# A change to a kernel

A Trainium2 kernel in Tile for eight cores. Each change is traced through the code before it is run; then its result is given, and at the end why.

## The inputs

From the reference program:

~~~python
kernel_name = 'mk_xattn_seq_d1_seqx_r4_9772ff'
~~~

The reference program's inputs, by name, type and shape, before any split over the cores:

~~~text
x: bfloat16 [16, 256, 256]
ctx_768: bfloat16 [16, 256, 192]
L0_xattn_ln1_g: bfloat16 [256]
L0_xattn_ln1_b: bfloat16 [256]
L0_xattn_ln2_g: bfloat16 [256]
L0_xattn_ln2_b: bfloat16 [256]
L0_xattn_ln3_g: bfloat16 [256]
L0_xattn_ln3_b: bfloat16 [256]
L0_xattn_sa_wq: bfloat16 [256, 1024]
L0_xattn_sa_wk: bfloat16 [256, 1024]
L0_xattn_sa_wv: bfloat16 [256, 1024]
L0_xattn_sa_wo: bfloat16 [1024, 256]
L0_xattn_sa_bo: bfloat16 [256]
L0_xattn_ca_wq: bfloat16 [256, 1024]
L0_xattn_ca_wk: bfloat16 [192, 1024]
L0_xattn_ca_wv: bfloat16 [192, 1024]
L0_xattn_ca_wo: bfloat16 [1024, 256]
L0_xattn_ca_bo: bfloat16 [256]
L0_xattn_ff_w1: bfloat16 [256, 2048]
L0_xattn_ff_b1: bfloat16 [2048]
L0_xattn_ff_w2: bfloat16 [1024, 256]
L0_xattn_ff_b2: bfloat16 [256]
~~~

## The kernel

This version passes the check below.

~~~python
from concourse import mybir
import concourse.bass as bass
from concourse.masks import make_identity
BF = mybir.dt.bfloat16
F32 = mybir.dt.float32
ALU = mybir.AluOpType
ACT = mybir.ActivationFunctionType
CORES = ("core_a", "core_b", "hbm")
P = 128
NB = 2
H = 16
EPS = 1e-5
def input_shard_spec():
    return {"x": (CORES, None, None), "ctx_768": (CORES, None, None)}
def kernel(tc, ins, outs):
    nc = tc.nc
    out = outs[0]
    g = lambda n: ins["L0_xattn_" + n]
    with (
        tc.sbuf_pool(name="const", bufs=1) as cst,
        tc.sbuf_pool(name="work", bufs=2) as wk,
        tc.psum_pool(name="psS", bufs=2) as psS,
        tc.psum_pool(name="psO", bufs=2) as psO,
        tc.psum_pool(name="psP", bufs=2) as psP,
    ):
        x = ins["x"]
        xt = []
        for b in range(NB):
            t = cst.tile([P, 2, 256], BF, name=f"x{b}")
            nc.sync.dma_start(out=t[:], in_=x[b].rearrange("(p j) d -> p j d", j=2))
            xt.append(t)
        vecs = cst.tile([28, 128], BF, name="vecs")
        r = 0
        for n in ("ln1_g", "ln1_b", "ln2_g", "ln2_b", "ln3_g", "ln3_b"):
            nc.scalar.dma_start(out=vecs[r : r + 2, :], in_=g(n)[:].rearrange("(c p) -> c p", p=128))
            r += 2
        nc.scalar.dma_start(out=vecs[12:28, :], in_=g("ff_b1")[:].rearrange("(c p) -> c p", p=128))
        def loadw(name, k, c, n):
            t = cst.tile([k, c, n], BF, name=name)
            nc.sync.dma_start(out=t[:], in_=g(name)[:, :].rearrange("(c k) n -> k c n", k=k))
            return t
        sa_wq = loadw("sa_wq", 128, 2, 1024)
        sa_wk = loadw("sa_wk", 128, 2, 1024)
        sa_wv = loadw("sa_wv", 128, 2, 1024)
        ct = []
        for b in range(NB):
            t = cst.tile([P, 2, 192], BF, name=f"c{b}")
            nc.sync.dma_start(out=t[:], in_=ins["ctx_768"][b].rearrange("(p j) d -> p j d", j=2))
            ct.append(t)
        ca_wk = loadw("ca_wk", 96, 2, 1024)
        ca_wv = loadw("ca_wv", 96, 2, 1024)
        sa_wo = loadw("sa_wo", 128, 8, 256)
        ca_wq = loadw("ca_wq", 128, 2, 1024)
        ca_wo = loadw("ca_wo", 128, 8, 256)
        ff_w1 = loadw("ff_w1", 128, 2, 2048)
        ff_w2 = loadw("ff_w2", 128, 8, 256)
        bias = {}
        for n in ("sa_bo", "ca_bo", "ff_b2"):
            t = cst.tile([P, 256], BF, name=n)
            nc.gpsimd.dma_start(out=t[:], in_=g(n)[:].unsqueeze(0).broadcast_to([P, 256]))
            bias[n] = t
        ident = cst.tile([P, P], BF, name="ident")
        make_identity(nc, ident[:])
        mhalf = cst.tile([P, 2], F32, name="mhalf")
        nc.gpsimd.memset(mhalf[:], -0.5)
        pv = psP.tile([P, 28], BF, name="pv", tag="pp")
        nc.tensor.transpose(pv[:], vecs[:], ident[:28, :28])
        vc = cst.tile([P, 28], F32, name="vc")
        nc.vector.tensor_copy(vc[:], pv[:])
        lng = lambda i, c: vc[:, 4 * i + c : 4 * i + c + 1]
        lnb = lambda i, c: vc[:, 4 * i + 2 + c : 4 * i + 3 + c]
        def layernorm_T(i, xin):
            st = wk.tile([P, 2, 6], F32, name="st")
            mv = wk.tile([P, 2, 2], F32, name="mv")
            for j in range(2):
                nc.vector.bn_stats(st[:, j, :], xin[:, j, :])
                nc.vector.bn_aggr(mv[:, j, :], st[:, j, :])
            ve = wk.tile([P, 2], F32, name="ve")
            nc.gpsimd.tensor_scalar(ve[:], mv[:, :, 1], EPS, None, ALU.add)
            rs = wk.tile([P, 2], F32, name="rs")
            nc.gpsimd.tensor_tensor(rs[:], ve[:], mhalf[:], ALU.pow)
            z = wk.tile([P, 2, 256], BF, name="z")
            pt = psP.tile([P, 2, 256], BF, name="pt", tag="pp")
            for j in range(2):
                nc.vector.tensor_scalar(z[:, j, :], xin[:, j, :], mv[:, j, 0:1], rs[:, j : j + 1], ALU.subtract, ALU.mult)
                for c in range(2):
                    nc.tensor.transpose(pt[:, c, j * 128 : (j + 1) * 128], z[:, j, c * 128 : (c + 1) * 128], ident[:])
            hT = wk.tile([P, 2, 256], BF, name="hT")
            for c in range(2):
                nc.vector.tensor_scalar(hT[:, c, :], pt[:, c, :], lng(i, c), lnb(i, c), ALU.mult, ALU.add)
            return hT
        evi = [0]
        def evac(o, i):
            evi[0] += 1
            if evi[0] % 3 == 0:
                nc.scalar.copy(o, i)
            else:
                nc.vector.tensor_copy(o, i)
        def projT(w, hT, name):
            o = wk.tile([P, 8, 256], BF, name=name)
            for m2 in range(4):
                ps = psP.tile([P, 2, 256], F32, name="ps", tag="pp")
                for mm in range(2):
                    m = m2 * 2 + mm
                    for c in range(2):
                        nc.tensor.matmul(ps[:, mm, :], w[:, c, m * 128 : (m + 1) * 128], hT[:, c, :], start=c == 0, stop=c == 1)
                evac(o[:, m2 * 2 : m2 * 2 + 2, :], ps[:])
            return o
        def projV(w, hT, name):
            o = wk.tile([P, 2, H, 65], BF, name=name)
            nc.gpsimd.memset(o[:, :, :, 64:65], 1.0)
            for kt in range(2):
                for hf in range(2):
                    ps = psP.tile([P, 8, 64], F32, name="ps", tag="pp")
                    for c in range(2):
                        nc.tensor.matmul(ps[:], hT[:, c, kt * 128 : (kt + 1) * 128], w[:, c, hf * 512 : (hf + 1) * 512], start=c == 0, stop=c == 1)
                    evac(o[:, kt, hf * 8 : (hf + 1) * 8, 0:64], ps[:])
            return o
        def attention(qT, kT, v):
            oT = wk.tile([P, 8, 256], BF, name="oT")
            for hp in range(8):
                s = psS.tile([P, 2, 2, 256], F32, name="s")
                for kt in range(2):
                    for j in range(2):
                        r = slice(64 * j, 64 * j + 64)
                        nc.tensor.matmul(s[:, j, kt, :], kT[r, hp, kt * 128 : (kt + 1) * 128], qT[r, hp, :], start=True, stop=True)
                p = wk.tile([P, 2, 2, 256], BF, name="p", bufs=3)
                nc.scalar.activation(p[:], s[:], ACT.Exp, scale=0.125)
                o = psO.tile([P, 2, 2, 65], F32, name="o")
                for qt in range(2):
                    for j in range(2):
                        for kt in range(2):
                            nc.tensor.matmul(o[:, qt, j, :], p[:, j, kt, qt * 128 : (qt + 1) * 128], v[:, kt, 2 * hp + j, :], start=kt == 0, stop=kt == 1)
                rec = wk.tile([P, 2, 2, 1], F32, name="rec")
                nc.vector.reciprocal(rec[:], o[:, :, :, 64:65])
                on = wk.tile([P, 2, 2, 64], BF, name="on", bufs=3)
                nc.vector.tensor_tensor(on[:], o[:, :, :, 0:64], rec[:].broadcast_to([P, 2, 2, 64]), ALU.mult)
                pt = psP.tile([P, 2, 128], BF, name="pt2", tag="pp")
                for qt in range(2):
                    nc.tensor.transpose(pt[:, qt, :], on[:, qt].rearrange("p a b -> p (a b)"), ident[:])
                nc.vector.tensor_copy(oT[:, hp, :], pt[:].rearrange("p a b -> p (a b)"))
            return oT
        def outproj(oT, w, res, name):
            ps = psP.tile([P, 2, 256], F32, name="ps", tag="pp")
            for qt in range(2):
                for c in range(8):
                    nc.tensor.matmul(ps[:, qt, :], oT[:, c, qt * 128 : (qt + 1) * 128], w[:, c, :], start=c == 0, stop=c == 7)
            o = wk.tile([P, 2, 256], F32, name=name)
            nc.vector.tensor_tensor(o[:], ps[:], res[:], ALU.add)
            return o
        def addbias(xin, b, name):
            o = wk.tile([P, 2, 256], F32, name=name)
            nc.gpsimd.tensor_tensor(o[:], xin[:], b[:].unsqueeze(1).broadcast_to([P, 2, 256]), ALU.add)
            return o
        def transpose_ctx(b):
            cT = wk.tile([96, 2, 256], BF, name="cT")
            pt = psP.tile([96, 2, 256], BF, name="pt", tag="pp")
            for j in range(2):
                for c in range(2):
                    nc.tensor.transpose(pt[:, c, j * 128 : (j + 1) * 128], ct[b][:, j, c * 96 : (c + 1) * 96], ident[:])
            nc.vector.tensor_copy(cT[:], pt[:])
            return cT
        fin = cst.tile([P, 4, 256], BF, name="fin")
        hT = [layernorm_T(0, xt[b]) for b in range(NB)]
        xb = [addbias(xt[b], bias["sa_bo"], "xb") for b in range(NB)]
        q = [None] * 2
        k = [None] * 2
        v = [None] * 2
        k2 = [None] * 2
        v2 = [None] * 2
        x1 = [None] * 2
        for b in range(NB):
            q[b] = projT(sa_wq, hT[b], "q")
            k[b] = projT(sa_wk, hT[b], "k")
            v[b] = projV(sa_wv, hT[b], "v")
        for b in range(NB):
            oT = attention(q[b], k[b], v[b])
            cT = transpose_ctx(b)
            k2[b] = projT(ca_wk, cT, "k2")
            v2[b] = projV(ca_wv, cT, "v2")
            x1[b] = outproj(oT, sa_wo, xb[b], "x1")
        for b in range(NB):
            h2 = layernorm_T(1, x1[b])
            xb1 = addbias(x1[b], bias["ca_bo"], "xb")
            q2 = projT(ca_wq, h2, "q")
            oT = attention(q2, k2[b], v2[b])
            x2 = outproj(oT, ca_wo, xb1, "x2")
            h3 = layernorm_T(2, x2)
            xb2 = addbias(x2, bias["ff_b2"], "xb")
            u = wk.tile([P, 8, 256], BF, name="u")
            for m in range(8):
                ps = psP.tile([P, 2, 256], F32, name="ps", tag="pp")
                for t in range(2):
                    mm = m + 8 * t
                    for c in range(2):
                        nc.tensor.matmul(ps[:, t, :], ff_w1[:, c, mm * 128 : (mm + 1) * 128], h3[:, c, :], start=c == 0, stop=c == 1)
                ge = wk.tile([P, 256], BF, name="ge")
                nc.scalar.activation(ge[:], ps[:, 1, :], ACT.Gelu, bias=vc[:, 20 + m : 21 + m])
                nc.vector.scalar_tensor_tensor(u[:, m, :], ps[:, 0, :], vc[:, 12 + m : 13 + m], ge[:], ALU.add, ALU.mult)
            ps = psP.tile([P, 2, 256], F32, name="ps", tag="pp")
            for qt in range(2):
                for c in range(8):
                    nc.tensor.matmul(ps[:, qt, :], u[:, c, qt * 128 : (qt + 1) * 128], ff_w2[:, c, :], start=c == 0, stop=c == 7)
            nc.vector.tensor_tensor(fin[:, 2 * b : 2 * b + 2, :], ps[:], xb2[:], ALU.add)
        every = cst.tile([P, 8, 1024], BF, name="every")
        with tc.collective(replica_groups=[list(range(8))], shared_outs=[every[:]], sems=1) as cc:
            (recv,) = cc.sems
            inc = cc.remote_dma_broadcast_einops(every[:], fin[:].rearrange("p a b -> p (a b)"), remote_sem=recv, repeat="R p f -> S p R f")
            cc.wait_inc(recv, inc, acquire=[every[:]])
        for b in range(NB):
            nc.sync.dma_start(
                out=out[:, :, :].rearrange("(r b) (p j) d -> b p r (j d)", b=2, j=2)[b],
                in_=every[:, :, b * 512 : (b + 1) * 512],
            )
~~~

## The check

Each version is built for the chip and then run in the instruction-level simulator with its race detector on. The run must end, and the outputs must be finite and agree with the reference within bounds. A version can fail by a data race, a semaphore race, a deadlock, NaN or inf, wrong values, a read of memory that it has not written, or a refusal by the build. The simulator fills memory that was never written with NaN and refuses most reads of bytes that still belong to an earlier tile. Tile gives a tile its slot at its first write; tiles of one tag take their slots in the order in which the code first writes them, while other ready work may be reordered; a deadlock over slots is found when the kernel is built.

## Change 1, to the kernel above

~~~diff
--- before.py
+++ after.py
@@ -10,205 +10,325 @@
 NB = 2
 H = 16
 EPS = 1e-5
+NWARM = 10
 def input_shard_spec():
     return {"x": (CORES, None, None), "ctx_768": (CORES, None, None)}
 def kernel(tc, ins, outs):
     nc = tc.nc
-    out = outs[0]
-    g = lambda n: ins["L0_xattn_" + n]
     with (
         tc.sbuf_pool(name="const", bufs=1) as cst,
         tc.sbuf_pool(name="work", bufs=2) as wk,
         tc.psum_pool(name="psS", bufs=2) as psS,
-        tc.psum_pool(name="psO", bufs=2) as psO,
+        tc.psum_pool(name="psO", bufs=1) as psO,
         tc.psum_pool(name="psP", bufs=2) as psP,
+        tc.manual_schedule(engines={mybir.EngineType.PE}),
     ):
-        x = ins["x"]
-        xt = []
+        emit(tc, nc, ins, outs[0], cst, wk, psS, psO, psP)
+def emit(tc, nc, ins, out, cst, wk, psS, psO, psP):
+    g = lambda n: ins["L0_xattn_" + n]
+    x = ins["x"]
+    vec1 = cst.tile([4, 128], BF, name="vec1")
+    vec2 = cst.tile([24, 128], BF, name="vec2")
+    def loadv(t, r, n, k):
+        nc.scalar.dma_start(out=t[r : r + k, :], in_=g(n)[:].rearrange("(c p) -> c p", p=128))
+    xt = [cst.tile([P, 2, 256], BF, name=f"x{b}") for b in range(NB)]
+    ct = [cst.tile([P, 2, 192], BF, name=f"c{b}") for b in range(NB)]
+    def loadx(b):
+        nc.sync.dma_start(out=xt[b][:], in_=x[b].rearrange("(p j) d -> p j d", j=2))
+    def loadc(b):
+        nc.sync.dma_start(out=ct[b][:], in_=ins["ctx_768"][b].rearrange("(p j) d -> p j d", j=2))
+    def loadw(name, k, c, n):
+        t = cst.tile([k, c, n], BF, name=name)
+        nc.sync.dma_start(out=t[:], in_=g(name)[:, :].rearrange("(c k) n -> k c n", k=k))
+        return t
+    loadx(0)
+    loadv(vec1, 0, "ln1_g", 2)
+    loadv(vec1, 2, "ln1_b", 2)
+    sa_wq = loadw("sa_wq", 128, 2, 1024)
+    sa_wk = loadw("sa_wk", 128, 2, 1024)
+    sa_wv = loadw("sa_wv", 128, 2, 1024)
+    loadx(1)
+    for i, n in enumerate(("ln2_g", "ln2_b", "ln3_g", "ln3_b")):
+        loadv(vec2, 2 * i, n, 2)
+    loadv(vec2, 8, "ff_b1", 16)
+    sa_wo = loadw("sa_wo", 128, 8, 256)
+    loadc(0)
+    loadc(1)
+    ca_wk = loadw("ca_wk", 96, 2, 1024)
+    ca_wv = loadw("ca_wv", 96, 2, 1024)
+    ca_wq = loadw("ca_wq", 128, 2, 1024)
+    ca_wo = loadw("ca_wo", 128, 8, 256)
+    ff_w1 = loadw("ff_w1", 128, 2, 2048)
+    ff_w2 = loadw("ff_w2", 128, 8, 256)
+    ident = cst.tile([P, P], BF, name="ident")
+    make_identity(nc, ident[:])
+    mhalf = cst.tile([P, 2], F32, name="mhalf")
+    nc.gpsimd.memset(mhalf[:], -0.5)
+    bias = {}
+    for n in ("sa_bo", "ca_bo", "ff_b2"):
+        t = cst.tile([P, 256], BF, name=n)
+        nc.gpsimd.dma_start(out=t[:], in_=g(n)[:].unsqueeze(0).broadcast_to([P, 256]))
+        bias[n] = t
+    warm = cst.tile([P, 512], BF, name="warm")
+    nc.vector.memset(warm[:], 0.0)
+    for _ in range(NWARM):
+        pw = psP.tile([P, 512], F32, name="pw", tag="pp")
+        nc.tensor.matmul(pw[:], warm[:, :128], warm[:], start=True, stop=True)
+    def vec_cols(t, n, name):
+        pv = psP.tile([P, n], BF, name="pv", tag="pp")
+        nc.tensor.transpose(pv[:], t[:], ident[:n, :n])
+        c = cst.tile([P, n], F32, name=name)
+        nc.vector.tensor_copy(c[:], pv[:])
+        return c
+    vcs = {}
+    def lngb(i, c):
+        t, o = (vcs[1], 0) if i == 0 else (vcs[2], 4 * (i - 1))
+        return t[:, o + c : o + c + 1], t[:, o + 2 + c : o + 3 + c]
+    def ln_stats(i, b, xin):
+        st = wk.tile([P, 2, 6], F32, name="st")
+        mv = wk.tile([P, 2, 2], F32, name="mv")
+        ve = wk.tile([P, 2], F32, name="ve")
+        rs = wk.tile([P, 2], F32, name="rs")
+        z = wk.tile([P, 2, 256], BF, name="z")
+        for j in range(2):
+            nc.vector.bn_stats(st[:, j, :], xin[:, j, :])
+            nc.vector.bn_aggr(mv[:, j, :], st[:, j, :])
+        nc.gpsimd.tensor_scalar(ve[:], mv[:, :, 1], EPS, None, ALU.add)
+        nc.gpsimd.tensor_tensor(rs[:], ve[:], mhalf[:], ALU.pow)
+        for j in range(2):
+            nc.vector.tensor_scalar(z[:, j, :], xin[:, j, :], mv[:, j, 0:1], rs[:, j : j + 1], ALU.subtract, ALU.mult)
+        return z
+    def ln_T(i, b, z):
+        pt = psP.tile([P, 2, 256], BF, name="pt", tag="pp")
+        for j in range(2):
+            for c in range(2):
+                nc.tensor.transpose(pt[:, c, j * 128 : (j + 1) * 128], z[:, j, c * 128 : (c + 1) * 128], ident[:])
+        hT = cst.tile([P, 2, 256], BF, name=f"hT{i}{b}")
+        for c in range(2):
+            gc, bc = lngb(i, c)
+            nc.vector.tensor_scalar(hT[:, c, :], pt[:, c, :], gc, bc, ALU.mult, ALU.add)
+        return hT
+    evi = [0]
+    def evac(o, i):
+        evi[0] += 1
+        if evi[0] % 5 in (0, 2):
+            nc.vector.tensor_copy(o, i)
+        else:
+            nc.scalar.copy(o, i)
+    def unitT(w, hT, o, m2):
+        ps = psP.tile([P, 2, 256], F32, name="ps", tag="pp")
+        for mm in range(2):
+            m = m2 * 2 + mm
+            for c in range(2):
+                nc.tensor.matmul(ps[:, mm, :], w[:, c, m * 128 : (m + 1) * 128], hT[:, c, :], start=c == 0, stop=c == 1)
+        evac(o[:, m2 * 2 : m2 * 2 + 2, :], ps[:])
+    def unitV(w, hT, o, kt, hf):
+        ps = psP.tile([P, 8, 64], F32, name="ps", tag="pp")
+        for c in range(2):
+            nc.tensor.matmul(ps[:], hT[:, c, kt * 128 : (kt + 1) * 128], w[:, c, hf * 512 : (hf + 1) * 512], start=c == 0, stop=c == 1)
+        evac(o[:, kt, hf * 8 : (hf + 1) * 8, 0:64], ps[:])
+    def newv(name):
+        o = cst.tile([P, 2, H, 65], BF, name=name)
+        nc.gpsimd.memset(o[:, :, :, 64:65], 1.0)
+        return o
+    newq = lambda name: cst.tile([P, 8, 256], BF, name=name)
+    T = {}
+    for a in "sc":
         for b in range(NB):
-            t = cst.tile([P, 2, 256], BF, name=f"x{b}")
-            nc.sync.dma_start(out=t[:], in_=x[b].rearrange("(p j) d -> p j d", j=2))
-            xt.append(t)
-        vecs = cst.tile([28, 128], BF, name="vecs")
-        r = 0
-        for n in ("ln1_g", "ln1_b", "ln2_g", "ln2_b", "ln3_g", "ln3_b"):
-            nc.scalar.dma_start(out=vecs[r : r + 2, :], in_=g(n)[:].rearrange("(c p) -> c p", p=128))
-            r += 2
-        nc.scalar.dma_start(out=vecs[12:28, :], in_=g("ff_b1")[:].rearrange("(c p) -> c p", p=128))
-        def loadw(name, k, c, n):
-            t = cst.tile([k, c, n], BF, name=name)
-            nc.sync.dma_start(out=t[:], in_=g(name)[:, :].rearrange("(c k) n -> k c n", k=k))
-            return t
-        sa_wq = loadw("sa_wq", 128, 2, 1024)
-        sa_wk = loadw("sa_wk", 128, 2, 1024)
-        sa_wv = loadw("sa_wv", 128, 2, 1024)
-        ct = []
-        for b in range(NB):
-            t = cst.tile([P, 2, 192], BF, name=f"c{b}")
-            nc.sync.dma_start(out=t[:], in_=ins["ctx_768"][b].rearrange("(p j) d -> p j d", j=2))
-            ct.append(t)
-        ca_wk = loadw("ca_wk", 96, 2, 1024)
-        ca_wv = loadw("ca_wv", 96, 2, 1024)
-        sa_wo = loadw("sa_wo", 128, 8, 256)
-        ca_wq = loadw("ca_wq", 128, 2, 1024)
-        ca_wo = loadw("ca_wo", 128, 8, 256)
-        ff_w1 = loadw("ff_w1", 128, 2, 2048)
-        ff_w2 = loadw("ff_w2", 128, 8, 256)
-        bias = {}
-        for n in ("sa_bo", "ca_bo", "ff_b2"):
-            t = cst.tile([P, 256], BF, name=n)
-            nc.gpsimd.dma_start(out=t[:], in_=g(n)[:].unsqueeze(0).broadcast_to([P, 256]))
-            bias[n] = t
-        ident = cst.tile([P, P], BF, name="ident")
-        make_identity(nc, ident[:])
-        mhalf = cst.tile([P, 2], F32, name="mhalf")
-        nc.gpsimd.memset(mhalf[:], -0.5)
-        pv = psP.tile([P, 28], BF, name="pv", tag="pp")
-        nc.tensor.transpose(pv[:], vecs[:], ident[:28, :28])
-        vc = cst.tile([P, 28], F32, name="vc")
-        nc.vector.tensor_copy(vc[:], pv[:])
-        lng = lambda i, c: vc[:, 4 * i + c : 4 * i + c + 1]
-        lnb = lambda i, c: vc[:, 4 * i + 2 + c : 4 * i + 3 + c]
-        def layernorm_T(i, xin):
-            st = wk.tile([P, 2, 6], F32, name="st")
-            mv = wk.tile([P, 2, 2], F32, name="mv")
-            for j in range(2):
-                nc.vector.bn_stats(st[:, j, :], xin[:, j, :])
-                nc.vector.bn_aggr(mv[:, j, :], st[:, j, :])
-            ve = wk.tile([P, 2], F32, name="ve")
-            nc.gpsimd.tensor_scalar(ve[:], mv[:, :, 1], EPS, None, ALU.add)
-            rs = wk.tile([P, 2], F32, name="rs")
-            nc.gpsimd.tensor_tensor(rs[:], ve[:], mhalf[:], ALU.pow)
-            z = wk.tile([P, 2, 256], BF, name="z")
-            pt = psP.tile([P, 2, 256], BF, name="pt", tag="pp")
-            for j in range(2):
-                nc.vector.tensor_scalar(z[:, j, :], xin[:, j, :], mv[:, j, 0:1], rs[:, j : j + 1], ALU.subtract, ALU.mult)
-                for c in range(2):
-                    nc.tensor.transpose(pt[:, c, j * 128 : (j + 1) * 128], z[:, j, c * 128 : (c + 1) * 128], ident[:])
-            hT = wk.tile([P, 2, 256], BF, name="hT")
+            T["q", a, b] = newq(f"q{a}{b}")
+            T["k", a, b] = newq(f"k{a}{b}")
+            T["v", a, b] = newv(f"v{a}{b}")
+            T["oT", a, b] = newq(f"oT{a}{b}")
+    hT = {}
+    cT = {}
+    W = {("q", "s"): sa_wq, ("k", "s"): sa_wk, ("v", "s"): sa_wv, ("q", "c"): ca_wq, ("k", "c"): ca_wk, ("v", "c"): ca_wv}
+    def src(t, a, b):
+        if a == "s":
+            return hT[0, b]
+        return hT[1, b] if t == "q" else cT[b]
+    def QK(t, a, b, u):
+        return lambda: unitT(W[t, a], src(t, a, b), T[t, a, b], u)
+    def V(a, b, kt, hf):
+        return lambda: unitV(W["v", a], src("v", a, b), T["v", a, b], kt, hf)
+    def tr_ctx(b):
+        t = cst.tile([96, 2, 256], BF, name=f"cT{b}")
+        pt = psP.tile([96, 2, 256], BF, name="pt", tag="pp")
+        for j in range(2):
             for c in range(2):
-                nc.vector.tensor_scalar(hT[:, c, :], pt[:, c, :], lng(i, c), lnb(i, c), ALU.mult, ALU.add)
-            return hT
-        evi = [0]
-        def evac(o, i):
-            evi[0] += 1
-            if evi[0] % 3 == 0:
-                nc.scalar.copy(o, i)
-            else:
-                nc.vector.tensor_copy(o, i)
-        def projT(w, hT, name):
-            o = wk.tile([P, 8, 256], BF, name=name)
-            for m2 in range(4):
-                ps = psP.tile([P, 2, 256], F32, name="ps", tag="pp")
-                for mm in range(2):
-                    m = m2 * 2 + mm
-                    for c in range(2):
-                        nc.tensor.matmul(ps[:, mm, :], w[:, c, m * 128 : (m + 1) * 128], hT[:, c, :], start=c == 0, stop=c == 1)
-                evac(o[:, m2 * 2 : m2 * 2 + 2, :], ps[:])
-            return o
-        def projV(w, hT, name):
-            o = wk.tile([P, 2, H, 65], BF, name=name)
-            nc.gpsimd.memset(o[:, :, :, 64:65], 1.0)
+                nc.tensor.transpose(pt[:, c, j * 128 : (j + 1) * 128], ct[b][:, j, c * 96 : (c + 1) * 96], ident[:])
+        evac(t[:], pt[:])
+        cT[b] = t
+    def addbias(xin, b, name):
+        o = cst.tile([P, 2, 256], F32, name=name)
+        nc.gpsimd.tensor_tensor(o[:], xin[:], b[:].unsqueeze(1).broadcast_to([P, 2, 256]), ALU.add)
+        return o
+    res = {}
+    zt = {}
+    def outproj_half(a, b, qt):
+        w = sa_wo if a == "s" else ca_wo
+        if qt == 0:
+            T["x", a, b] = cst.tile([P, 2, 256], F32, name=f"x{a}{b}")
+        o = T["x", a, b]
+        ps = psP.tile([P, 256], F32, name="ps", tag="pp")
+        for c in range(8):
+            nc.tensor.matmul(ps[:], T["oT", a, b][:, c, qt * 128 : (qt + 1) * 128], w[:, c, :], start=c == 0, stop=c == 7)
+        nc.vector.tensor_tensor(o[:, qt, :], ps[:], res[a, b][:, qt, :], ALU.add)
+        if qt == 1:
+            i = 1 if a == "s" else 2
+            zt[i, b] = ln_stats(i, b, o)
+            res["c" if a == "s" else "f", b] = addbias(o, bias["ca_bo" if a == "s" else "ff_b2"], f"res{a}{b}")
+    def OP(a, b, qt):
+        return lambda: outproj_half(a, b, qt)
+    def LNT(i, b):
+        def f():
+            hT[i, b] = ln_T(i, b, zt[i, b])
+        return f
+    groups = [(a, b, gi) for a in "sc" for b in range(NB) for gi in range(4)]
+    ptiles = {}
+    otile = {}
+    def S(n):
+        a, b, gi = groups[n]
+        qT, kT = T["q", a, b], T["k", a, b]
+        ss = []
+        for i in range(2):
+            hp = 2 * gi + i
+            s = psS.tile([P, 2, 2, 256], F32, name="s")
             for kt in range(2):
-                for hf in range(2):
-                    ps = psP.tile([P, 8, 64], F32, name="ps", tag="pp")
-                    for c in range(2):
-                        nc.tensor.matmul(ps[:], hT[:, c, kt * 128 : (kt + 1) * 128], w[:, c, hf * 512 : (hf + 1) * 512], start=c == 0, stop=c == 1)
-                    evac(o[:, kt, hf * 8 : (hf + 1) * 8, 0:64], ps[:])
-            return o
-        def attention(qT, kT, v):
-            oT = wk.tile([P, 8, 256], BF, name="oT")
-            for hp in range(8):
-                s = psS.tile([P, 2, 2, 256], F32, name="s")
-                for kt in range(2):
-                    for j in range(2):
-                        r = slice(64 * j, 64 * j + 64)
-                        nc.tensor.matmul(s[:, j, kt, :], kT[r, hp, kt * 128 : (kt + 1) * 128], qT[r, hp, :], start=True, stop=True)
-                p = wk.tile([P, 2, 2, 256], BF, name="p", bufs=3)
-                nc.scalar.activation(p[:], s[:], ACT.Exp, scale=0.125)
-                o = psO.tile([P, 2, 2, 65], F32, name="o")
-                for qt in range(2):
-                    for j in range(2):
-                        for kt in range(2):
-                            nc.tensor.matmul(o[:, qt, j, :], p[:, j, kt, qt * 128 : (qt + 1) * 128], v[:, kt, 2 * hp + j, :], start=kt == 0, stop=kt == 1)
-                rec = wk.tile([P, 2, 2, 1], F32, name="rec")
-                nc.vector.reciprocal(rec[:], o[:, :, :, 64:65])
-                on = wk.tile([P, 2, 2, 64], BF, name="on", bufs=3)
-                nc.vector.tensor_tensor(on[:], o[:, :, :, 0:64], rec[:].broadcast_to([P, 2, 2, 64]), ALU.mult)
-                pt = psP.tile([P, 2, 128], BF, name="pt2", tag="pp")
-                for qt in range(2):
-                    nc.tensor.transpose(pt[:, qt, :], on[:, qt].rearrange("p a b -> p (a b)"), ident[:])
-                nc.vector.tensor_copy(oT[:, hp, :], pt[:].rearrange("p a b -> p (a b)"))
-            return oT
-        def outproj(oT, w, res, name):
-            ps = psP.tile([P, 2, 256], F32, name="ps", tag="pp")
+                for j in range(2):
+                    r = slice(64 * j, 64 * j + 64)
+                    nc.tensor.matmul(s[:, j, kt, :], kT[r, hp, kt * 128 : (kt + 1) * 128], qT[r, hp, :], start=True, stop=True)
+            ss.append(s)
+        for i in range(2):
+            p = wk.tile([P, 2, 2, 256], BF, name="p", bufs=4)
+            nc.scalar.activation(p[:], ss[i][:], ACT.Exp, scale=0.125)
+            ptiles[n, i] = p
+    def AV(n):
+        a, b, gi = groups[n]
+        v = T["v", a, b]
+        o = psO.tile([P, 2, 512], F32, name="o")
+        otile[n] = o
+        for i in range(2):
+            p = ptiles[n, i]
+            hp = 2 * gi + i
+            ov = o[:, i, 0:260].rearrange("p (a b c) -> p a b c", a=2, b=2)
             for qt in range(2):
-                for c in range(8):
-                    nc.tensor.matmul(ps[:, qt, :], oT[:, c, qt * 128 : (qt + 1) * 128], w[:, c, :], start=c == 0, stop=c == 7)
-            o = wk.tile([P, 2, 256], F32, name=name)
-            nc.vector.tensor_tensor(o[:], ps[:], res[:], ALU.add)
-            return o
-        def addbias(xin, b, name):
-            o = wk.tile([P, 2, 256], F32, name=name)
-            nc.gpsimd.tensor_tensor(o[:], xin[:], b[:].unsqueeze(1).broadcast_to([P, 2, 256]), ALU.add)
-            return o
-        def transpose_ctx(b):
-            cT = wk.tile([96, 2, 256], BF, name="cT")
-            pt = psP.tile([96, 2, 256], BF, name="pt", tag="pp")
-            for j in range(2):
-                for c in range(2):
-                    nc.tensor.transpose(pt[:, c, j * 128 : (j + 1) * 128], ct[b][:, j, c * 96 : (c + 1) * 96], ident[:])
-            nc.vector.tensor_copy(cT[:], pt[:])
-            return cT
-        fin = cst.tile([P, 4, 256], BF, name="fin")
-        hT = [layernorm_T(0, xt[b]) for b in range(NB)]
-        xb = [addbias(xt[b], bias["sa_bo"], "xb") for b in range(NB)]
-        q = [None] * 2
-        k = [None] * 2
-        v = [None] * 2
-        k2 = [None] * 2
-        v2 = [None] * 2
-        x1 = [None] * 2
-        for b in range(NB):
-            q[b] = projT(sa_wq, hT[b], "q")
-            k[b] = projT(sa_wk, hT[b], "k")
-            v[b] = projV(sa_wv, hT[b], "v")
-        for b in range(NB):
-            oT = attention(q[b], k[b], v[b])
-            cT = transpose_ctx(b)
-            k2[b] = projT(ca_wk, cT, "k2")
-            v2[b] = projV(ca_wv, cT, "v2")
-            x1[b] = outproj(oT, sa_wo, xb[b], "x1")
-        for b in range(NB):
-            h2 = layernorm_T(1, x1[b])
-            xb1 = addbias(x1[b], bias["ca_bo"], "xb")
-            q2 = projT(ca_wq, h2, "q")
-            oT = attention(q2, k2[b], v2[b])
-            x2 = outproj(oT, ca_wo, xb1, "x2")
-            h3 = layernorm_T(2, x2)
-            xb2 = addbias(x2, bias["ff_b2"], "xb")
-            u = wk.tile([P, 8, 256], BF, name="u")
-            for m in range(8):
-                ps = psP.tile([P, 2, 256], F32, name="ps", tag="pp")
-                for t in range(2):
+                for j in range(2):
+                    for kt in range(2):
+                        nc.tensor.matmul(ov[:, qt, j, :], p[:, j, kt, qt * 128 : (qt + 1) * 128], v[:, kt, 2 * hp + j, :], start=kt == 0, stop=kt == 1)
+        ov = o[:, :, 0:260].rearrange("p i (a c) -> p i a c", a=4)
+        rec = recs[:, n]
+        nc.vector.reciprocal(rec[:], ov[:, :, :, 64:65])
+        on = wk.tile([P, 2, 4, 64], BF, name="on", bufs=3)
+        nc.vector.tensor_tensor(on[:], ov[:, :, :, 0:64], rec[:].broadcast_to([P, 2, 4, 64]), ALU.mult)
+        ptiles[n] = on
+    def TR(n):
+        a, b, gi = groups[n]
+        on = ptiles[n]
+        pt = psP.tile([P, 2, 2, 128], BF, name="pt2", tag="pp")
+        for i in range(2):
+            for qt in range(2):
+                nc.tensor.transpose(pt[:, i, qt, :], on[:, i, 2 * qt : 2 * qt + 2, :].rearrange("p a b -> p (a b)"), ident[:])
+        nc.vector.tensor_copy(T["oT", a, b][:, 2 * gi : 2 * gi + 2, :], pt[:].rearrange("p i a b -> p i (a b)"))
+    recs = cst.tile([P, 16, 2, 4, 1], F32, name="recs")
+    fin = [[cst.tile([P, 256], BF, name=f"fin{b}{qt}") for qt in range(2)] for b in range(NB)]
+    u = [cst.tile([P, 8, 256], BF, name=f"u{b}") for b in range(NB)]
+    def FF1(b, m2):
+        def f():
+            s = psS.tile([P, 2, 2, 256], F32, name="s")
+            h3 = hT[2, b]
+            for i in range(2):
+                m = 2 * m2 + i
+                for t in (1, 0):
                     mm = m + 8 * t
                     for c in range(2):
-                        nc.tensor.matmul(ps[:, t, :], ff_w1[:, c, mm * 128 : (mm + 1) * 128], h3[:, c, :], start=c == 0, stop=c == 1)
-                ge = wk.tile([P, 256], BF, name="ge")
-                nc.scalar.activation(ge[:], ps[:, 1, :], ACT.Gelu, bias=vc[:, 20 + m : 21 + m])
-                nc.vector.scalar_tensor_tensor(u[:, m, :], ps[:, 0, :], vc[:, 12 + m : 13 + m], ge[:], ALU.add, ALU.mult)
-            ps = psP.tile([P, 2, 256], F32, name="ps", tag="pp")
+                        nc.tensor.matmul(s[:, i, t, :], ff_w1[:, c, mm * 128 : (mm + 1) * 128], h3[:, c, :], start=c == 0, stop=c == 1)
+            for i in range(2):
+                m = 2 * m2 + i
+                ge = wk.tile([P, 256], BF, name="ge", bufs=4)
+                nc.scalar.activation(ge[:], s[:, i, 1, :], ACT.Gelu, bias=vcs[2][:, 16 + m : 17 + m])
+                nc.vector.scalar_tensor_tensor(u[b][:, m, :], s[:, i, 0, :], vcs[2][:, 8 + m : 9 + m], ge[:], ALU.add, ALU.mult)
+        return f
+    def FF2(b, qt):
+        def f():
+            ps = psP.tile([P, 256], F32, name="ps", tag="pp")
+            for c in range(8):
+                nc.tensor.matmul(ps[:], u[b][:, c, qt * 128 : (qt + 1) * 128], ff_w2[:, c, :], start=c == 0, stop=c == 7)
+            nc.vector.tensor_tensor(fin[b][qt][:], ps[:], res["f", b][:, qt, :], ALU.add)
+        return f
+    zt[0, 0] = ln_stats(0, 0, xt[0])
+    vcs[1] = vec_cols(vec1, 4, "lnc1")
+    hT[0, 0] = ln_T(0, 0, zt[0, 0])
+    zt[0, 1] = ln_stats(0, 1, xt[1])
+    for b in range(NB):
+        res["s", b] = addbias(xt[b], bias["sa_bo"], f"xb{b}")
+    def VEC2():
+        vcs[2] = vec_cols(vec2, 24, "lnc2")
+    CTX = lambda b: (lambda: tr_ctx(b))
+    s0 = [QK("q", "s", 0, 0), QK("k", "s", 0, 0)]
+    plan = {
+        0: [QK("q", "s", 0, 1), QK("k", "s", 0, 1), V("s", 0, 0, 0), V("s", 0, 1, 0)],
+        1: [QK("q", "s", 0, 2), QK("k", "s", 0, 2), V("s", 0, 0, 1), V("s", 0, 1, 1), LNT(0, 1)],
+        2: [QK("q", "s", 0, 3), QK("k", "s", 0, 3), QK("q", "s", 1, 0), QK("k", "s", 1, 0)],
+        3: [QK("q", "s", 1, 1), QK("k", "s", 1, 1), V("s", 1, 0, 0), V("s", 1, 1, 0)],
+        4: [QK("q", "s", 1, 2), V("s", 1, 0, 1), QK("k", "s", 1, 2), VEC2, V("s", 1, 1, 1), OP("s", 0, 0), OP("s", 0, 1)],
+        5: [QK("q", "s", 1, 3), QK("k", "s", 1, 3), CTX(0), QK("k", "c", 0, 0), V("c", 0, 0, 0)],
+        6: [CTX(1), V("c", 0, 1, 0), LNT(1, 0), QK("k", "c", 0, 1), QK("q", "c", 0, 0)],
+        7: [QK("q", "c", 0, 1), V("c", 0, 0, 1), V("c", 0, 1, 1), QK("k", "c", 0, 2)],
+        8: [QK("q", "c", 0, 2), QK("k", "c", 0, 3), QK("q", "c", 0, 3), OP("s", 1, 0), OP("s", 1, 1)],
+        9: [QK("k", "c", 1, 0), V("c", 1, 0, 0), V("c", 1, 1, 0)],
+        10: [QK("k", "c", 1, 1), LNT(1, 1), QK("q", "c", 1, 0)],
+        11: [QK("q", "c", 1, 1), QK("k", "c", 1, 2), V("c", 1, 0, 1)],
+        12: [V("c", 1, 1, 1), QK("q", "c", 1, 2), QK("k", "c", 1, 3), OP("c", 0, 0), OP("c", 0, 1)],
+        13: [QK("q", "c", 1, 3)],
+        14: [LNT(2, 0)],
+        15: [],
+    }
+    for f in s0:
+        f()
+    for n in range(16):
+        S(n)
+        fl = list(plan[n])
+        if n == 0:
+            for f in fl:
+                f()
+            continue
+        k1 = max(0, min(1, len(fl) - 2))
+        for f in fl[:k1]:
+            f()
+        AV(n - 1)
+        for f in fl[k1 : k1 + 2]:
+            f()
+        TR(n - 1)
+        for f in fl[k1 + 2 :]:
+            f()
+    groups8 = [list(range(8))]
+    every = [[cst.tile([P, 8, 256], BF, name=f"ev{b}{qt}") for qt in range(2)] for b in range(NB)]
+    with tc.collective(replica_groups=groups8, shared_outs=[every[b][qt][:] for b in range(NB) for qt in range(2)], sems=4) as cc:
+        incs = {}
+        def send(b, qt):
+            e = every[b][qt]
+            incs[b, qt] = cc.remote_dma_broadcast_einops(e[:], fin[b][qt][:], remote_sem=cc.sems[2 * b + qt], repeat="R p f -> S p R f")
+        FF1(0, 0)()
+        AV(15)
+        FF1(0, 1)()
+        TR(15)
+        outproj_half("c", 1, 0)
+        outproj_half("c", 1, 1)
+        FF1(0, 2)()
+        FF1(0, 3)()
+        FF2(0, 0)()
+        send(0, 0)
+        FF2(0, 1)()
+        send(0, 1)
+        LNT(2, 1)()
+        for m in range(4):
+            FF1(1, m)()
+        FF2(1, 0)()
+        send(1, 0)
+        FF2(1, 1)()
+        send(1, 1)
+        ov = out[:, :, :].rearrange("(r b) (p j) d -> b j p r d", b=2, j=2)
+        for b in range(NB):
             for qt in range(2):
-                for c in range(8):
-                    nc.tensor.matmul(ps[:, qt, :], u[:, c, qt * 128 : (qt + 1) * 128], ff_w2[:, c, :], start=c == 0, stop=c == 7)
-            nc.vector.tensor_tensor(fin[:, 2 * b : 2 * b + 2, :], ps[:], xb2[:], ALU.add)
-        every = cst.tile([P, 8, 1024], BF, name="every")
-        with tc.collective(replica_groups=[list(range(8))], shared_outs=[every[:]], sems=1) as cc:
-            (recv,) = cc.sems
-            inc = cc.remote_dma_broadcast_einops(every[:], fin[:].rearrange("p a b -> p (a b)"), remote_sem=recv, repeat="R p f -> S p R f")
-            cc.wait_inc(recv, inc, acquire=[every[:]])
-        for b in range(NB):
-            nc.sync.dma_start(
-                out=out[:, :, :].rearrange("(r b) (p j) d -> b p r (j d)", b=2, j=2)[b],
-                in_=every[:, :, b * 512 : (b + 1) * 512],
-            )
+                cc.wait_inc(cc.sems[2 * b + qt], incs[b, qt], acquire=[every[b][qt][:]])
+                nc.sync.dma_start(out=ov[b, qt], in_=every[b][qt][:])
~~~

### Trace

1. Hunks in order.
 - `NWARM = 10` is new.
 - `psO` goes to `bufs=1`, `tc.manual_schedule(engines={PE})` opens, and the body moves to `emit`.
 - `vecs` (28 rows) is split into `vec1` (4) and `vec2` (24), so the column indices change.
 - Loads are reordered; a `warm` tile and ten matmuls on tag `pp` are added.
 - Layernorm is split into `ln_stats`/`ln_T`; `evac` has a new ratio.
 - q/k/v/oT/x/res/u become constants.
 - Attention is split into `S`, `AV`, `TR` over 16 groups driven by `plan`. `o` is now `[P, 2, 512]`, `p` has 4 buffers, and `recs` is shared.
 - FF1 moves to tag `s`; `fin` and `every` are each split in four.
 - The collective has four semaphores and contains compute, waits and output DMAs.

2. PSUM space. `s` is 2*2*256*4 = 4096 bytes, two banks, times 2 buffers = 4 banks. `o` is 2*512*4 = 4096 bytes, one buffer = 2 banks. `pp` is at most 2 KiB, two buffers = 2 banks. That gives 8 of 8, so it fits exactly.

3. SBUF space, in KiB: weights 44; q, k, oT 12*4 = 48; v 4*4160 bytes = 16.25; `every` 16; x results 8; residuals 12; u 8; hT 6; the rest of the constants about 12. Work: p 8, on 3, ge 2, z 2, small stats. The total is near 186 of about 208, with ample margin. Names in `cst` stay distinct: `xs0` against `x0`, `ress0` against `resc0`, `c0` against `cT0`.

4. Who writes the vector columns? `vec1` rows 0..3 are `ln1_g`, `ln1_b`; `lngb(0, c)` takes c and 2+c. `vec2` has ln2 at 0..3, ln3 at 4..7 and `ff_b1` at 8..23. `lngb(2, c)` has o=4, so columns 4+c and 6+c. FF1's gate uses `16 + m` for mm = m+8, the value part `8 + m`. All match. `VEC2` is called in plan 4, and its first user `LNT(1, 0)` is in plan 6.

5. Are q and k units written before S reads them? Unit m2 writes m = 2*m2 and 2*m2+1; group gi reads the same two. S(0): `s0`. S(1): unit 1 in plan 0. S(2): plan 1. S(3): plan 2. S(4): batch 1 unit 0, plan 2, whose source `hT[0, 1]` comes from plan 1. S(5): plan 3; S(6): plan 4; S(7): plan 5. S(8): k in 5, q in 6 after `LNT(1,0)`. S(9): k in 6, q in 7. S(10): k in 7, q in 8. S(11): both in 8. S(12): k in 9, q in 10 after `LNT(1,1)`. S(13): 10 and 11. S(14): k in 11, q in 12. S(15): k in 12, q in 13. No gap.

6. The v reads. Half hf holds heads 0-7 or 8-15, and gi reads heads 4gi..4gi+3, so gi 0,1 need hf 0. AV(0) in trip 1 has both halves from plan 0; AV(2) in trip 3 from plan 1; AV(4) from plan 3; AV(6) from plan 4; AV(8) from plans 5 and 6; AV(10) from 7; AV(12) from 9; AV(14) in trip 15 from 11 and 12. The ones column comes from `newv`. `cT[0]` precedes its users within plan 5; `cT[1]` is in plan 6 and used from 9.

7. Can an output projection run before its last oT columns? In trip 4, seven entries give k1 = 1: one entry, AV(3), two entries, TR(3), then VEC2, V, OP, OP. In trips 8 and 12, five entries give the same split, so both OPs follow TR(7) and TR(11). In trip 14, one entry gives k1 = 0: AV(13), `LNT(2,0)`, TR(13). `zt[2,0]` was made in trip 12. After the loop, TR(15) precedes `outproj_half("c", 1, ...)`. Closed by the slice `fl[k1 + 2 :]`.

8. Slots under fixed TensorE order. Trip n's S asks for two `s` slots freed by the Exps of trip n-1, which need only `p` slots. Four `p` slots hold trips n-1 and n; those of n-2 are freed by AV(n-2), issued in trip n-1 before S(n). AV(n) needs the one `o` slot, freed by the reciprocal and multiply of n-1, both VectorE work depending on nothing later. Each `pp` tile that is read is drained by a VectorE or ScalarE instruction whose other inputs already exist. `z` is written (0,0),(0,1),(1,0),(1,1),(2,0),(2,1), with each transposed before the one two later. FF1(0,0) takes an `s` slot freed by S(15)'s Exp. AV(15) then needs `p` of 15, already written by ScalarE. No cycle appears.

9. Accumulation and bank sharing. `ov = o[:, i, 0:260]` sits in bank i with 260 of 512 floats; the four kt pairs are closed one after another, so a `start` clears bits only of finished groups. FF1 finishes t=1 before starting t=0 in one bank. The Trainium skill's PSUM page says a second opening clears the bank's bits but not its data, so finished columns keep their sums. ScalarE and VectorE reads of one FF1 bank are ordered by Tile's bank tracking. In S, the row tiles j=0 and j=1 write `s[:, j, ...]`, separate banks, so the PSUM page's row-tile collision does not arise.

10. Warm matmuls write `pw`, which nobody reads; the operand is memset first. A later 4-row transpose reuses such a bank with no drain between. Could it overlap an earlier write? The warm matmul occupies all 128 rows, including the transpose's row group, so the two are not disjoint row tiles; the TensorE page has matmuls start and complete in program order. It closes. Transpose counts 4, 24 and 128 are even, so pairs land properly.

11. Shapes. `on` is [P, i, 2qt+j, 64]; TR takes `2 * qt : 2 * qt + 2`, giving 128 columns in head order, and writes oT as [P, 2, 256]. `recs[:, n]` is [P,2,4,1], a separate region per n. Only one operand of each VectorE op is PSUM; GpSimd touches SBUF alone.

12. Collective. Each `send(b, qt)` follows FF2's write of its own `fin` tile, and `every` tiles and semaphores are one per send, so no increment of one send can meet another's wait. `acquire=[every[b][qt][:]]` precedes each output DMA. Output row (r b)(2p+j) comes from `fin[b][j]`, which holds query columns j*128+p; this agrees with the input layout. Compute inside the block comes before the waits and every core runs the same order. How the builder treats compute and reads inside the block is not printed.

13. Weighing. No fault was found in reads, slots, banks or values. The riskiest access is the output read of `every` inside the collective, closed by its `cc.wait_inc` on a private semaphore; next is the single `o` buffer under fixed order, closed by step 8. The forecast is that it passes, with residual doubt about the manual schedule around the collective.

Verdict before the run: it passes the check (chance of passing: 85 in 100).

### Result

The version passed the check.

## Why change 1 passed

A near version deadlocked:

~~~text
concourse.bass_interp.DeadlockException: Deadlock detected!
Tile vc1_225 (needed by I-226, InstTensorCopy from kernel.py::81) is waiting for a slot of tag 'vc1' (without tag= or offset=, a tile's tag is its name) of pool 'const' (bufs=1); all of that tag's slots are held by vc1_200.
If the tiles on a line above must be live at the same time, raise bufs= for their tag or give some of them another tag.
Core 0, ins I-233, InstTensorScalarPtr from kernel.py::109 deadlocked waiting for instruction I-226, InstTensorCopy from kernel.py::81 to complete in instruction I-233
[cut]
~~~

From that version to this one:

~~~diff
--- before.py
+++ after.py
@@ -257,5 +257,5 @@
         return f
     zt[0, 0] = ln_stats(0, 0, xt[0])
-    vcs[1] = vec_cols(vec1, 4, "vc1")
+    vcs[1] = vec_cols(vec1, 4, "lnc1")
     hT[0, 0] = ln_T(0, 0, zt[0, 0])
     zt[0, 1] = ln_stats(0, 1, xt[1])
@@ -263,5 +263,5 @@
         res["s", b] = addbias(xt[b], bias["sa_bo"], f"xb{b}")
     def VEC2():
-        vcs[2] = vec_cols(vec2, 24, "vc2")
+        vcs[2] = vec_cols(vec2, 24, "lnc2")
     CTX = lambda b: (lambda: tr_ctx(b))
     s0 = [QK("q", "s", 0, 0), QK("k", "s", 0, 0)]
@@ -279,6 +279,6 @@
         10: [QK("k", "c", 1, 1), LNT(1, 1), QK("q", "c", 1, 0)],
         11: [QK("q", "c", 1, 1), QK("k", "c", 1, 2), V("c", 1, 0, 1)],
-        12: [V("c", 1, 1, 1), QK("q", "c", 1, 2), OP("c", 0, 0), OP("c", 0, 1)],
-        13: [QK("k", "c", 1, 3), QK("q", "c", 1, 3)],
+        12: [V("c", 1, 1, 1), QK("q", "c", 1, 2), QK("k", "c", 1, 3), OP("c", 0, 0), OP("c", 0, 1)],
+        13: [QK("q", "c", 1, 3)],
         14: [LNT(2, 0)],
         15: [],
~~~

Tiles in `const` have one slot per tag, and a tile without `tag=` takes its name as tag. The change builds value tiles through `T["v", a, b] = newv(f"v{a}{b}")`, so one is `vc1`, and `newv` writes it at once with the ones-column memset. The column tile is now `vec_cols(vec1, 4, "lnc1")`, which matches no other name.

In the near version that call used `"vc1"`. The message names the two: `vc1_225`, needed by an InstTensorCopy, waits on a slot of tag `vc1` held by `vc1_200`. The holder must be the value tile, the only other tile of that name in the code: its memset comes first, and its last reader, AV(15), stands in the fixed TensorE order behind projections of `hT[0, 0]`, which needs the column copy through `lngb(0, c)`. `"vc2"` matched nothing, since b stops at 1.

The third hunk guards a fault the message did not reach. With four entries in trip 12, k1 is 1, so `fl[k1 : k1 + 2]` holds `QK("q", "c", 1, 2)` and `OP("c", 0, 0)`, ahead of TR(11), which writes `oT` columns 6 and 7. Five entries put both OPs after `TR(n - 1)`. That read of unwritten bytes was not run.

The deciding rule, one slot per name, comes from the message and the code.

The trace in hindsight. The forecast was right. Step 3 touched the decisive check with "Names in `cst` stay distinct", but its examples left out `lnc1` and `vc1`, the two tiles that shared one name in the near version. Step 7 decided the other risk: its split of trips 4, 8 and 12 recounts correctly, and five entries in trip 12 are what keep the OPs behind TR(11).

Step 6 is false in "AV(0) in trip 1 has both halves from plan 0": plan 0 makes kt 0 and 1 of hf 0 only; hf 1 comes in plan 1. AV(0) needs only hf 0, so its conclusion stands.

Step 12 left open compute inside the collective block; the pass settles it for the check, not for the chip.

To carry over. When tiles get formatted names in a pool with `bufs=1`, expand every pattern and compare it with each literal name. When a plan list is cut by position, recount which entries fall before the write they read, as with `OP` and `TR` here.
